# Moving the cross-attention key-weight loads on the SP queue to a fixed slot of every fourth head, within a kernel that splits and stores its weights on chip

A Trainium2 kernel in raw Bass, reviewed for correctness before it was run.

## The reference

~~~python
import numpy as np
import jax
import jax.numpy as jnp
def _softmax(x, axis=-1):
    return jax.nn.softmax(x, axis=axis)
def _gelu(x):
    return jax.nn.gelu(x, approximate=True)
def _silu(x):
    return jax.nn.silu(x)
def _sigmoid(x):
    return jax.nn.sigmoid(x)
def _layernorm(x, axis=-1, eps=1e-05):
    m = jnp.mean(x, axis=axis, keepdims=True)
    v = jnp.var(x, axis=axis, keepdims=True)
    return (x - m) / jnp.sqrt(v + eps)
def _scatter_add(tgt, idx, src, axis=0):
    return tgt.at[idx].add(src)
def _segment_sum(src, seg, n):
    return jax.ops.segment_sum(src, seg, n)
kernel_name = 'mk_decoder_postln_d1_seqx_r8_446e17'
def setup_inputs(seed: int=0):
    np.random.seed(seed)
    _w = jnp.asarray
    def _rec_inputs():
        import jax
        import jax.numpy as jnp
        _rk = jax.random.key(seed)
        x = -0.0003929 + 0.9999 * jax.random.normal(jax.random.fold_in(_rk, 1), (4, 256, 512), jnp.float32)
        _lenS = 256 - jax.random.randint(jax.random.fold_in(_rk, 7), (4,), 0, max(1, 256 // 4) + 1, jnp.int32)
        _lenS2 = 1601 - jax.random.randint(jax.random.fold_in(_rk, 8), (4,), 0, max(1, 1601 // 4) + 1, jnp.int32)
        _ctx_4096P = jax.random.normal(jax.random.fold_in(_rk, 11), (4, 16, 512), jnp.float32)
        _ctx_4096c = jax.random.dirichlet(jax.random.fold_in(_rk, 511), 0.3 * jnp.ones((16,), jnp.float32), (4, 1601))
        _ctx_4096t = jnp.einsum('bsk,bkd->bsd', _ctx_4096c, _ctx_4096P)
        _ctx_4096t = _ctx_4096t * jax.lax.rsqrt(jnp.mean(jnp.square(_ctx_4096t)) + 1e-12) * 0.953939
        ctx_4096 = 2.81802e-05 + 1.00001 * (_ctx_4096t + 0.3 * jax.random.normal(jax.random.fold_in(_rk, 611), (4, 1601, 512), jnp.float32))
        return (x, ctx_4096)
    x, ctx_4096 = _rec_inputs()
    def _L0_attn_setup():
        import jax, jax.numpy as jnp
        import numpy as np
        import math
        D_MODEL = 512
        N_HEADS = 32
        D_HEAD = D_MODEL // N_HEADS
        SEQ = 256
        BATCH = 1
        def rope(x):
            S = x.shape[2]
            D = x.shape[-1]
            theta = 1.0 / 10000.0 ** (jnp.arange(0, D, 2, dtype=jnp.float32) / D)
            ang = jnp.arange(S, dtype=jnp.float32)[:, None] * theta[None, :]
            cos = jnp.cos(ang)
            sin = jnp.sin(ang)
            x_even = x[..., ::2]
            x_odd = x[..., 1::2]
            rot_even = x_even * cos - x_odd * sin
            rot_odd = x_even * sin + x_odd * cos
            return jnp.stack((rot_even, rot_odd), axis=-1).reshape(x.shape)
        key = jax.random.key(seed)
        ks = jax.random.split(key, 9)
        scale = 1.0 / math.sqrt(D_MODEL)
        return {'x': jax.random.normal(ks[0], (BATCH, SEQ, D_MODEL), dtype=jnp.float32), 'Wq': jax.random.normal(ks[1], (D_MODEL, D_MODEL), dtype=jnp.float32) * scale, 'bq': jnp.zeros((D_MODEL,), dtype=jnp.float32), 'Wk': jax.random.normal(ks[2], (D_MODEL, D_MODEL), dtype=jnp.float32) * scale, 'bk': jnp.zeros((D_MODEL,), dtype=jnp.float32), 'Wv': jax.random.normal(ks[3], (D_MODEL, D_MODEL), dtype=jnp.float32) * scale, 'bv': jnp.zeros((D_MODEL,), dtype=jnp.float32), 'Wo': jax.random.normal(ks[4], (D_MODEL, D_MODEL), dtype=jnp.float32) * scale, 'bo': jnp.zeros((D_MODEL,), dtype=jnp.float32)}
    _L0_attn_all = _L0_attn_setup()
    _L0_attn_in = {k: v for k, v in _L0_attn_all.items() if k in ('Wq', 'bq', 'Wk', 'bk', 'Wv', 'bv', 'Wo', 'bo')}
    del _L0_attn_all
    def _L0_xattn_setup():
        import jax, jax.numpy as jnp
        import numpy as np
        HID = 512
        NHEAD = 32
        NKV = 8
        HDIM = 128
        G = NHEAD // NKV
        key = jax.random.key(seed)
        ks = jax.random.split(key, 6)
        s = 0.02
        B, L = (2, 256)
        return {'query': jax.random.normal(ks[0], (B, L, HID), jnp.float32), 'kv': jax.random.normal(ks[1], (B, L, HID), jnp.float32), 'Wq': jax.random.normal(ks[2], (HID, NHEAD * HDIM), jnp.float32) * s, 'bq': jnp.zeros((NHEAD * HDIM,), jnp.float32), 'Wkv': jax.random.normal(ks[3], (HID, 2 * NKV * HDIM), jnp.float32) * s, 'bkv': jnp.zeros((2 * NKV * HDIM,), jnp.float32), 'Wo': jax.random.normal(ks[4], (NHEAD * HDIM, HID), jnp.float32) * s, 'bo': jnp.zeros((HID,), jnp.float32)}
    _L0_xattn_all = _L0_xattn_setup()
    _L0_xattn_in = {k: v for k, v in _L0_xattn_all.items() if k in ('Wq', 'bq', 'Wkv', 'bkv', 'Wo', 'bo')}
    del _L0_xattn_all
    def _L0_ffn_setup():
        import jax, jax.numpy as jnp
        import numpy as np
        N_EXPERTS = 28
        TOP_K = 2
        RANK = 8
        LORA_ALPHA = 16
        SCALING = LORA_ALPHA / RANK
        TEMP = 1.0
        key = jax.random.key(seed)
        ks = jax.random.split(key, 5)
        B, S, D_IN, D_OUT = (4, 256, 512, 512)
        x = jax.random.normal(ks[0], (B, S, D_IN), dtype=jnp.float32)
        base_W = jax.random.normal(ks[1], (D_OUT, D_IN), dtype=jnp.float32) * (1.0 / np.sqrt(D_IN))
        gate_W = jax.random.normal(ks[2], (N_EXPERTS, D_IN), dtype=jnp.float32) * (1.0 / np.sqrt(D_IN))
        lora_A = jax.random.normal(ks[3], (N_EXPERTS, RANK, D_IN), dtype=jnp.float32) * (1.0 / np.sqrt(D_IN))
        lora_B = jax.random.normal(ks[4], (N_EXPERTS, D_OUT, RANK), dtype=jnp.float32) * 0.01
        return {'x': x, 'base_W': base_W, 'gate_W': gate_W, 'lora_A': lora_A, 'lora_B': lora_B}
    _L0_ffn_all = _L0_ffn_setup()
    _L0_ffn_in = {k: v for k, v in _L0_ffn_all.items() if k in ('base_W', 'gate_W', 'lora_A', 'lora_B')}
    del _L0_ffn_all
    return {'x': x, 'ctx_4096': ctx_4096, 'L0_attn_Wq': _L0_attn_in['Wq'], 'L0_attn_bq': _L0_attn_in['bq'], 'L0_attn_Wk': _L0_attn_in['Wk'], 'L0_attn_bk': _L0_attn_in['bk'], 'L0_attn_Wv': _L0_attn_in['Wv'], 'L0_attn_bv': _L0_attn_in['bv'], 'L0_attn_Wo': _L0_attn_in['Wo'], 'L0_attn_bo': _L0_attn_in['bo'], 'L0_xattn_Wq': _L0_xattn_in['Wq'], 'L0_xattn_bq': _L0_xattn_in['bq'], 'L0_xattn_Wkv': _L0_xattn_in['Wkv'], 'L0_xattn_bkv': _L0_xattn_in['bkv'], 'L0_xattn_Wo': _L0_xattn_in['Wo'], 'L0_xattn_bo': _L0_xattn_in['bo'], 'L0_ffn_base_W': _L0_ffn_in['base_W'], 'L0_ffn_gate_W': _L0_ffn_in['gate_W'], 'L0_ffn_lora_A': _L0_ffn_in['lora_A'], 'L0_ffn_lora_B': _L0_ffn_in['lora_B']}
def reference(x, ctx_4096, L0_attn_Wq, L0_attn_bq, L0_attn_Wk, L0_attn_bk, L0_attn_Wv, L0_attn_bv, L0_attn_Wo, L0_attn_bo, L0_xattn_Wq, L0_xattn_bq, L0_xattn_Wkv, L0_xattn_bkv, L0_xattn_Wo, L0_xattn_bo, L0_ffn_base_W, L0_ffn_gate_W, L0_ffn_lora_A, L0_ffn_lora_B):
    import jax
    import jax.numpy as jnp
    def _L0_attn_ref(x, Wq, bq, Wk, bk, Wv, bv, Wo, bo):
        import jax, jax.numpy as jnp
        import numpy as np
        import math
        D_MODEL = 512
        N_HEADS = 32
        D_HEAD = D_MODEL // N_HEADS
        SEQ = 256
        BATCH = 1
        def rope(x):
            S = x.shape[2]
            D = x.shape[-1]
            theta = 1.0 / 10000.0 ** (jnp.arange(0, D, 2, dtype=jnp.float32) / D)
            ang = jnp.arange(S, dtype=jnp.float32)[:, None] * theta[None, :]
            cos = jnp.cos(ang)
            sin = jnp.sin(ang)
            x_even = x[..., ::2]
            x_odd = x[..., 1::2]
            rot_even = x_even * cos - x_odd * sin
            rot_odd = x_even * sin + x_odd * cos
            return jnp.stack((rot_even, rot_odd), axis=-1).reshape(x.shape)
        B, S, _ = x.shape
        def proj(W, b):
            h = x @ W.T + b
            return h.reshape(B, S, N_HEADS, D_HEAD).transpose(0, 2, 1, 3)
        Q = rope(proj(Wq, bq))
        K = rope(proj(Wk, bk))
        V = proj(Wv, bv)
        scores = jnp.einsum('bhqd,bhkd->bhqk', Q, K) / math.sqrt(D_HEAD)
        causal = jnp.tril(jnp.ones((S, S), dtype=bool))
        scores = jnp.where(causal[None, None], scores, jnp.float32(-jnp.inf))
        attn = jax.nn.softmax(scores, axis=-1)
        out = jnp.einsum('bhqk,bhkd->bhqd', attn, V)
        out = out.transpose(0, 2, 1, 3).reshape(B, S, N_HEADS * D_HEAD)
        return out @ Wo.T + bo
    def _L0_xattn_ref(query, kv, Wq, bq, Wkv, bkv, Wo, bo):
        import jax, jax.numpy as jnp
        import numpy as np
        HID = 512
        NHEAD = 32
        NKV = 8
        HDIM = 128
        G = NHEAD // NKV
        B, L, _ = query.shape
        Lk = kv.shape[1]
        scale = jnp.asarray(1.0 / np.sqrt(HDIM), query.dtype)
        q = (query @ Wq + bq).reshape(B, L, NKV, G, HDIM)
        k_, v_ = jnp.split(kv @ Wkv + bkv, 2, axis=-1)
        k = k_.reshape(B, Lk, NKV, HDIM)
        v = v_.reshape(B, Lk, NKV, HDIM)
        scores = jnp.einsum('blkgd,bmkd->bkglm', q, k) * scale
        attn = jax.nn.softmax(scores, axis=-1)
        o = jnp.einsum('bkglm,bmkd->blkgd', attn, v).reshape(B, L, NHEAD * HDIM)
        return o @ Wo + bo
    def _L0_ffn_ref(x, base_W, gate_W, lora_A, lora_B):
        import jax, jax.numpy as jnp
        import numpy as np
        N_EXPERTS = 28
        TOP_K = 2
        RANK = 8
        LORA_ALPHA = 16
        SCALING = LORA_ALPHA / RANK
        TEMP = 1.0
        B, S, D_in = x.shape
        xf = x.reshape(B * S, D_in)
        base = xf @ base_W.T
        logits = xf @ gate_W.T
        top_vals, top_idx = jax.lax.top_k(logits, TOP_K)
        top_probs = jax.nn.softmax(top_vals / TEMP, axis=-1)
        N = xf.shape[0]
        gate_full = jnp.zeros((N, N_EXPERTS), dtype=xf.dtype).at[jnp.arange(N)[:, None], top_idx].add(top_probs)
        h = jnp.einsum('nd,erd->ner', xf, lora_A)
        h = h * (gate_full * SCALING)[:, :, None]
        lora_out = jnp.einsum('ner,eor->no', h, lora_B)
        out = base + lora_out
        return out.reshape(B, S, -1)
    x = _layernorm(x + _L0_attn_ref(x, L0_attn_Wq, L0_attn_bq, L0_attn_Wk, L0_attn_bk, L0_attn_Wv, L0_attn_bv, L0_attn_Wo, L0_attn_bo), axis=-1)
    x = _layernorm(x + _L0_xattn_ref(x, ctx_4096, L0_xattn_Wq, L0_xattn_bq, L0_xattn_Wkv, L0_xattn_bkv, L0_xattn_Wo, L0_xattn_bo), axis=-1)
    x = _layernorm(x + _L0_ffn_ref(x, L0_ffn_base_W, L0_ffn_gate_W, L0_ffn_lora_A, L0_ffn_lora_B), axis=-1)
    return x
_drawn_inputs = setup_inputs
def setup_inputs(seed=0):
    import zlib
    import numpy as np
    out = dict(_drawn_inputs(seed))
    spreads = {'L0_attn_bq': (0.0, 0.521),
     'L0_attn_bk': (0.0, 0.554),
     'L0_attn_bv': (0.0, 0.1),
     'L0_attn_bo': (0.0, 0.1),
     'L0_xattn_bq': (0.0, 0.8),
     'L0_xattn_bkv': (0.0, 0.1),
     'L0_xattn_bo': (0.0, 0.1)}
    factors = {'L0_xattn_Wq': 3.083}
    for name, (base, spread) in spreads.items():
        noise = np.random.default_rng([zlib.crc32(name.encode()), seed]).standard_normal(out[name].shape)
        drawn = base * np.exp(spread * noise) if base else spread * noise
        out[name] = jnp.asarray(drawn.astype(out[name].dtype))
    for name, factor in factors.items():
        out[name] = (out[name] * factor).astype(out[name].dtype)
    return out
~~~

## The kernel before

This version deadlocked:

~~~text
DeadlockException: Deadlock detected!
simulate(): machine quiescent with 5 timeline(s) still parked — deadlock:
  core 0 I-1577: parked on SemWait { wait: SyncWait { sync_type: semaphore, id: 109, ant_name: Some("raw_ld0"), wait_mode: sem_ge_imm, wait_value: Some(304), wait_reg: None }, receive_overhead_ns: 8 }
  core 0 I-16140: parked on SemWait { wait: SyncWait { sync_type: semaphore, id: 168, ant_name: Some("pr_ok"), wait_mode: sem_ge_imm, wait_value: Some(24), wait_reg: None }, receive_overhead_ns: 11 }
  core 0 I-260: parked on SemWait { wait: SyncWait { sync_type: semaphore, id: 153, ant_name: Some("w_st"), wait_mode: sem_ge_imm, wait_value: Some(672), wait_reg: None }, receive_overhead_ns: 0 }
  core 0 I-28840: parked on SemWait { wait: SyncWait { sync_type: semaphore, id: 175, ant_name: Some("oc_ok"), wait_mode: sem_ge_imm, wait_value: Some(3), wait_reg: None }, receive_overhead_ns: 12 }
  core 0 I-6139: parked on SemWait { wait: SyncWait { sync_type: semaphore, id: 166, ant_name: Some("sb_ok"), wait_mode: sem_ge_imm, wait_value: Some(24), wait_reg: None }, receive_overhead_ns: 4 }
  Core 0: SP waits for an instruction of its own.
  Core 0: SP is stuck at I-260 (DMACopy, kernel.py:268): w_st (Sem153) is 608 and must be >= 672. SP I-264 (DMACopy, kernel.py:259) would add 16, but comes 2 instructions after this wait, on the same engine; 121 more instructions would add to it.
[cut]
~~~

Parts that the change does not touch are left out, as marked.

~~~python
from contextlib import ExitStack
import numpy as np
import concourse.bass as bass
from concourse import mybir
F32 = mybir.dt.float32
F32R = mybir.dt.float32r
BF16 = mybir.dt.bfloat16
U32 = mybir.dt.uint32
ALU = mybir.AluOpType
ACT = mybir.ActivationFunctionType
AX = mybir.AxisListType
P = 128
B, S, D = 4, 256, 512
DC = D // P
TB = S // P
NH, DH = 32, 16
HB = P // DH
NM = NH // HB
XH, XKV, XD = 32, 8, 128
G = XH // XKV
NP = XKV // 2
LK = 1601
KT = (LK + P - 1) // P
LAST = LK - (KT - 1) * P
LKP = LK + 1
NE, RANK = 28, 8
ER = NE * RANK
LORA_SCALING = 16 / 8
GA = NE + ER
EPS = 1e-5
NEG = -1.0e30
XSCALE = 1.0 / float(np.sqrt(XD))
SSCALE = 1.0 / float(np.sqrt(DH))
KCH = [(0, 400), (400, 400), (800, 400), (1200, 402)]
CTX_PIECES = [(0, 400), (400, 800), (800, 1200), (1200, LK)]
CTX_N = DC * len(CTX_PIECES)
RING = 2
PH = 4
NHD = 2 * G
NHB = NP * NHD
NSL = (KT + 1) // 2
KEYS = [[(i, LAST if i == KT - 1 else P) for i in (2 * s, 2 * s + 1) if i < KT] for s in range(NSL)]
SCORE, SHIFT, EXP, LOW, VALUE = -13, -4, -3, -2, 0
MAX_TURN, MAX_COL, MAX_ROW, SUM_COL, SUM_ROW, HEAD_SUM, HEAD_END = -6, -5, -4, 5, 6, 7, 8
SLOTS = range(SCORE, NSL * NHB + HEAD_END)
# ... lines 46 to 48 left out
def head_of(g, start):
    h, s = divmod(g - start, NSL)
    return [h] if s == 0 and 0 <= h < NHB else []
FIRST_JOBS = [("K", 0, 0), ("K", 0, 1), ("K", 0, 2), ("K", 0, 3), ("Q", 0, 0)]
LAST_JOBS = [("O", NP - 1, 6), ("O", NP - 1, 7)]
O_SLOTS = [(3, 3, 5), (2, 5, 6), (2, 5, 6), (3, 1, 3)]
def jobs_by_slot():
    jobs = {g: [] for g in SLOTS}
    for i in range(KT):
        jobs[SCORE + i].append(("V", 0, i))
    for p in range(1, NP):
        for i in range(KT):
            jobs[NSL * (NHD * p - 1) + 1 + i * 10 // 12].append(("V", p, i))
    for c in range(1, XKV):
        for j, (head, s) in enumerate(((-3, 4), (-3, 5), (-3, 6), (-2, 1))):
            jobs[NSL * (G * c + head) + s].append(("K", c // 2, c % 2 * len(KCH) + j))
    for h in range(1, NHB):
        jobs[NSL * h + SCORE - 6].append(("Q",) + divmod(h, NHD))
# ... lines 67 to 71 left out
JOBS = jobs_by_slot()
JOB_AT = {j: i for i, j in enumerate(FIRST_JOBS + [j for g in SLOTS for j in JOBS[g]] + LAST_JOBS)}
NJ = len(JOB_AT)
HIGH_AT = {j: i for i, j in enumerate(j for j in JOB_AT if j[0] != "O")}
NHI = len(HIGH_AT)
assert NJ == NP * (2 * len(KCH) + KT + 2 * NHD)
def chunk_of(s):
    return min(min(LK, 2 * P * (s + 1)) - 1, LK - 2) // KCH[0][1]
def last_slot_of(j):
    a, n = KCH[j]
    return min(a + n - 1, LK - 1) // (2 * P)
PIECE_SLOTS = (0, 2, 4)
C_ID, C_HM, C_IOTA, C_EPS, C_BK, C_BV, C_BQ, C_SW, C_EO, C_TAIL, C_ONE = 0, 128, 136, 164, 165, 173, 181, 213, 341, 343, 344
C_N = C_ONE + 1
W_QK = 2 * D + 2
W_PIECES = [w for p in range(NP) for w in
# ... lines 88 to 90 left out
W_N = len(W_PIECES)
W_AT = {w: i for i, w in enumerate(W_PIECES)}
SA_RAW = ["c", "w", "c", "w", "c", "w", "c"]
SA_W = SA_RAW.count("w")
HEAD_W = 3
def raw_at(b, m, i):
    if b == 0:
        return m * len(SA_RAW) + i
    return NM * len(CTX_PIECES) * b + W_N + m * len(CTX_PIECES) + i
def raw_of_weight(k):
    if k < NM * SA_W:
        return raw_at(0, k // SA_W, 2 * (k % SA_W) + 1)
    return NM * len(SA_RAW) + k - NM * SA_W
NSH = NM * HB
QUAD_AT = {0: 0, 3: 1}
# ... lines 106 to 111 left out
def build(nc, x, x_t, ctx_t, ws, wso, wk_in, wv_in, wq_in, wo_in, bo_s, bo_x, wb, wga, wlb, rope, consts, wk2, wv2, wq2, wo2, out, nb=B):
    with ExitStack() as ctx:
        def sb(name, shape, dt=F32, stack=ctx):
            return stack.enter_context(nc.sbuf_tensor(name, shape, dt))
        def sem(name):
            return ctx.enter_context(nc.semaphore(name))
# ... lines 118 to 168 left out
            pt = sb("pt", [P, 2, 384], stack=st)
            nmx = sb("nmx", [P, 3, 2], stack=st)
            sm = sb("sm", [P, 3, 2], stack=st)
            rsm = sb("rsm", [P, 3, 2], stack=st)
            ots = sb("ots", [P, NM, S], stack=st)
            xt = sb("xt", [P, DC, S], stack=st)
        kh = sb("kh", [P, LKP], F32R)
        kl = sb("kl", [P, LKP], F32R)
        qh = sb("qh", [P, G, S], F32R)
        ql = sb("ql", [P, G, S], F32R)
        vh = sb("vh", [P, KT, 2 * P], F32R)
        vl = sb("vl", [P, KT, 2 * P], F32R)
        kept_s = sb("kept_s", [P, 2, KT, S])
        ph = sb("ph", [P, PH, 512], F32R)
        pl = sb("pl", [P, PH, 512], F32R)
        orw = sb("orw", [P, 2, S])
        oh = sb("oh", [P, 4, S], F32R)
        ol = sb("ol", [P, 4, S], F32R)
        xh = sb("xh", [P, DC, S], F32R)
        xl = sb("xl", [P, DC, S], F32R)
        mrow = sb("mrow", [P, 2, S])
        mxa = sb("mxa", [P, 2 * S])
        sua = sb("sua", [P, 2 * S])
        mcol = sb("mcol", [P, TB])
        rs = sb("rs", [P, TB])
        bank = [ctx.enter_context(nc.psum_tensor(f"bank{i}", [P, 512], F32)) for i in range(3)]
        sp4 = ctx.enter_context(nc.psum_tensor("sp4", [P, 4, 512], F32))
        dn = ctx.enter_context(nc.psum_tensor("dn", [P, 512], F32))
        mx, pv = sp4[:, 0:2, :], sp4[:, 2:4, :]
        pj, s_bank, s_turn = bank[0], [bank[1][:, :], bank[2][:, :], mx[:, 0, :], mx[:, 1, :], pv[:, 0, :]], pv[:, 1, :]
        sbank, pbank, mbank = [bank[2][:, :], sp4[:, 0, :]], [sp4[:, 1, :], sp4[:, 2, :]], sp4[:, 3, :]
        c_ld, c_set, phase, passed = (sem(n) for n in ("c_ld", "c_set", "phase", "passed"))
        x_ld, xt_ld, rp_ld, f_ld, stored = (sem(n) for n in ("x_ld", "xt_ld", "rp_ld", "f_ld", "stored"))
        raw_ld = [sem(f"raw_ld{n}") for n in range(2)]
        raw_free, split_hi = sem("raw_free"), sem("split_hi")
        bias_ok, f_res = (sem(n) for n in ("bias_ok", "f_res"))
        ln, ln_sd, xt_ps, xt_ok, xl_ok = (sem(n) for n in ("ln", "ln_sd", "xt_ps", "xt_ok", "xl_ok"))
        f_mm, f_base, f_v, f_e, f_t, f_tc, f_o = (sem(n) for n in ("f_mm", "f_base", "f_v", "f_e", "f_t", "f_tc", "f_o"))
        wqk_ld, wv_ld, wo1_ld, s_qk, s_sw, s_vp = (sem(n) for n in ("wqk_ld", "wv_ld", "wo1_ld", "s_qk", "s_sw", "s_vp"))
        s_qkb, s_rope, s_v, s_vz = (sem(n) for n in ("s_qkb", "s_rope", "s_v", "s_vz"))
        s_qm, s_sc, s_mx, s_exp, s_rs, s_pn = (sem(n) for n in ("s_qm", "s_sc", "s_mx", "s_exp", "s_rs", "s_pn"))
        s_tp, s_ptc, s_pv, s_ot, s_y, s_res = (sem(n) for n in ("s_tp", "s_ptc", "s_pv", "s_ot", "s_y", "s_res"))
        wk_ld, wvx_ld, wo_ld, w_hi, w_st = (sem(n) for n in ("wk_ld", "wvx_ld", "wo_ld", "w_hi", "w_st"))
        wq_ld = [sem(f"wq_ld{n}") for n in range(2)]
        job, job_hi, freed = sem("job"), sem("job_hi"), sem("freed")
        sc_mm, cp_ok, mx_ok, tm_mm, mc_ok, mr_mm, mr_ok = (sem(n) for n in ("sc_mm", "cp_ok", "mx_ok", "tm_mm", "mc_ok", "mr_mm", "mr_ok"))
        sb_ok, ph_ok, pr_ok, pl_ok, su_ok, sx_mm, rs_ok = (sem(n) for n in ("sb_ok", "ph_ok", "pr_ok", "pl_ok", "su_ok", "sx_mm", "rs_ok"))
        pv_mm, rd_mm, oc_ok, nm_ok, oh_ok, ot_ok = (sem(n) for n in ("pv_mm", "rd_mm", "oc_ok", "nm_ok", "oh_ok", "ot_ok"))
        N_CONST = 2 * 16
        N_ROPE = 6
        N_LN = 7
        N_FV = 7 + 4 + 2 * TB + 1 + TB
        def ring(b, *job_):
            return b * NJ + JOB_AT[job_]
        def ring_bank(b, *job_):
            return bank[ring(b, *job_) % RING]
        def jobs_to(b, *job_):
            return b * NJ + JOB_AT[job_] + 1
        def high_to(b, *job_):
            return b * NHI + HIGH_AT[job_] + 1
        block = ctx.enter_context(nc.Block())
        @block.sync
        def _(sp):
            sp.dma_start(cst[:, :], consts).then_inc(c_ld, 16)
            sp.dma_start(box[:, :], bo_x).then_inc(c_ld, 16)
            for s_, n in ((x_ld, 32), (xt_ld, 16), (rp_ld, 16), (f_ld, 48),
                          (wqk_ld, 16), (wv_ld, 16), (wo1_ld, 16), (stored, 16)):
                sp.sem_inc(s_, n)
            def first_weights():
                sp.dma_start(wqk[:, :], ws[0, :, 0:W_QK]).then_inc(wqk_ld, 16)
                sp.dma_start(rp[:, :, :], rope).then_inc(rp_ld, 16)
                sp.dma_start(wv[:, :], ws[0, :, W_QK:W_QK + D]).then_inc(wv_ld, 16)
                sp.dma_start(wos[:, :, :], wso).then_inc(wo1_ld, 16)
                sp.dma_start(bos[:, :], bo_s).then_inc(x_ld, 16)
            def load_raw(r, src, width):
                if r >= 2:
                    sp.wait_ge(raw_free, r - 1)
                sp.dma_start(raw[:, r % 2, 0:width], src).then_inc(raw_ld[r % 2], 16)
            def load_context(b, m, k, r):
                a, z = CTX_PIECES[k]
                load_raw(r, ctx_t[b, m, :, a:z], z - a)
            def load_weight(k):
                kind, i, c = W_PIECES[k]
                src = {"k": wk_in, "v": wv_in, "q": wq_in, "o": wo_in}[kind]
                load_raw(raw_of_weight(k), src[i, :, c * 512:(c + 1) * 512], 512)
            def store_weight(k):
                kind, i, c = W_PIECES[k]
                dst = {"k": wk2, "v": wv2, "q": wq2, "o": wo2}[kind]
                cols = slice(c * 512, (c + 1) * 512)
                sp.wait_ge(w_hi, k + 1)
                sp.dma_start(dst[i, :, 0, cols], hib[:, :].bitcast(F32)).then_inc(w_st, 16)
                sp.wait_ge(raw_free, raw_of_weight(k) + 1)
                sp.dma_start(dst[i, :, 1, cols], lob[:, :].bitcast(F32)).then_inc(w_st, 16)
            def kept(b, *piece):
                if b == 0:
                    sp.wait_ge(w_st, 32 * (W_AT[piece] + 1))
            def load_k(t, kv):
                if t < nb * NP:
                    kept(t // NP, "k", 2 * (t % NP) + kv, 0)
                    sp.dma_start(wk[:, :, :, :].bitcast(F32), wk2[2 * (t % NP) + kv].rearrange("p e (c n) -> p e c n", c=DC)).then_inc(wk_ld, 16)
            def load_v(t):
                if t < nb * NP:
                    kept(t // NP, "v", t % NP, 1)
                    sp.dma_start(wvx[:, :, :, :].bitcast(F32), wv2[t % NP].rearrange("p e (c n) -> p e c n", c=DC)).then_inc(wvx_ld, 16)
            def load_q(n):
                if n < nb * NHB:
                    kept(n // NHB, "q", n % NHB, 0)
                    sp.dma_start(wq[:, n % 2, :, :, :].bitcast(F32),
                                 wq2[n % NHB].rearrange("p e (c n) -> p e c n", c=DC)).then_inc(wq_ld[n % 2], 16)
            def load_o(k):
                if k < nb * NHB // 2:
                    i = k % (NHB // 2)
                    kept(k // (NHB // 2), "o", 2 * i + 1, 0)
                    sp.dma_start(wo[:, :, :, :].bitcast(F32), wo2[2 * i:2 * i + 2].rearrange("n p e d -> p n e d")).then_inc(wo_ld, 16)
            sp.dma_start(xt[:, :, :], x_t[0]).then_inc(xt_ld, 16)
            first_weights()
            sp.dma_start(xres[:, :, :], x[0]).then_inc(x_ld, 16)
            for b in range(nb):
                for m in range(NM):
                    t = b * NM + m
                    if m + 1 < NM:
                        sp.wait_ge(s_qk, at(t, 2, 2))
                        sp.wait_ge(s_qkb, at(t, 2, 2))
                        sp.dma_start(wqk[:, :], ws[m + 1, :, 0:W_QK]).then_inc(wqk_ld, 16)
                        sp.wait_ge(s_vp, at(t, 1, 1))
                        sp.dma_start(wv[:, :], ws[m + 1, :, W_QK:W_QK + D]).then_inc(wv_ld, 16)
                    for k in range(len(CTX_PIECES)):
                        load_context(b, m, k, raw_at(b, m, 2 * k if b == 0 else k))
                        if b == 0:
                            if k:
                                store_weight(m * SA_W + k - 1)
                            if k < SA_W:
                                load_weight(m * SA_W + k)
                if b == 0:
                    load_k(0, 0)
                    load_q(0)
                    load_q(1)
                    load_v(0)
                def used(j):
                    kind, p, i = j
                    if kind == "K" and i % len(KCH) == len(KCH) - 1:
                        c = 2 * p + i // len(KCH) + 1
                        sp.wait_ge(job, jobs_to(b, *j))
                        load_k(b * NP + c // 2, c % 2)
                    elif kind == "Q":
                        sp.wait_ge(job, jobs_to(b, *j))
                        load_q(b * NHB + p * NHD + i + 2)
                    elif kind == "O" and i % 2:
                        sp.wait_ge(job, jobs_to(b, *j))
                        load_o((b * NHB + p * NHD + i + 1) // 2)
                for j in FIRST_JOBS:
                    used(j)
                for g in SLOTS:
                    h, s = divmod(g, NSL)
                    if b == 0 and 0 <= h < NHB and s in PIECE_SLOTS:
                        k = NM * SA_W + HEAD_W * h + PIECE_SLOTS.index(s)
                        if k == NM * SA_W:
                            load_weight(k)
                        if k + 1 < W_N:
                            load_weight(k + 1)
                        if k < W_N:
                            store_weight(k)
                    if b == 0 and (h, s) == (2, 0):
                        load_o(0)
                    if 0 <= h < NHB and h % NHD == 4 and s == 6:
                        sp.wait_ge(job, jobs_to(b, "V", h // NHD, KT - 1))
                        load_v(b * NP + h // NHD + 1)
                    for j in JOBS[g]:
                        used(j)
                sp.wait_ge(sc_mm, (b + 1) * NHB * NSL)
                sp.dma_start(wgat[:, :, :], wga).then_inc(f_ld, 16)
                sp.dma_start(wbt[:, :, :], wb).then_inc(f_ld, 16)
                sp.dma_start(wlbt[:, :, :], wlb).then_inc(f_ld, 16)
                sp.wait_ge(job, (b + 1) * NJ)
                load_o((b + 1) * NHB // 2)
                first_weights()
                sp.wait_ge(f_base, at(b, 1, 1))
                sp.dma_start(xt[:, :, :], x_t[b + 1]).then_inc(xt_ld, 16)
                sp.wait_ge(ln, at(b, 3 * N_LN, 3 * N_LN))
                sp.dma_start(out[b], xres[:, :, :]).then_inc(stored, 16)
                sp.wait_ge(stored, at(b, 16, 16))
                sp.dma_start(xres[:, :, :], x[b + 1]).then_inc(x_ld, 16)
            for load, primed, in_sequence in ((x_ld, 32, 32), (xt_ld, 16, 16), (rp_ld, 16, 16), (wqk_ld, 16, 16 * NM),
                                              (wv_ld, 16, 16 * NM), (wo1_ld, 16, 16)):
                sp.wait_ge(load, primed + nb * in_sequence + (32 if load is x_ld else 16))
        @block.gpsimd
        def _(pool):
            nc.gpsimd.memset(ctxh[:, :, LK:LKP].bitcast(F32), 0.0).then_inc(c_set, 1)
            nc.gpsimd.memset(ctxl[:, :, LK:LKP].bitcast(F32), 0.0).then_inc(c_set, 1)
            nc.gpsimd.memset(identb[:, :], 0.0).then_inc(c_set, 1)
            nc.gpsimd.memset(maskb[:, :, :], 0.0).then_inc(c_set, 1)
            pool.wait_ge(c_set, 4)
            nc.gpsimd.affine_select(out=identb[:, :], in_=identb[:, :], compare_op=ALU.not_equal, fill=1.0,
                                    base=0, pattern=[[-1, P]], channel_multiplier=1).then_inc(c_set, 1)
            nc.gpsimd.affine_select(out=maskb[:, :, :], in_=maskb[:, :, :], compare_op=ALU.is_ge, fill=NEG,
                                    base=0, pattern=[[0, 2], [-1, P]], channel_multiplier=1).then_inc(c_set, 1)
            pool.sem_inc(bias_ok, 2 * TB)
            pool.wait_ge(c_ld, N_CONST)
            pool.sem_inc(ot_ok, 1)
            nc.gpsimd.memset(vx[:, :, :, :], 0.0).then_inc(s_vz, 1)
            def ctx_low_part(b, m, k, r):
                a, z = CTX_PIECES[k]
                pool.wait_ge(split_hi, b * CTX_N + m * len(CTX_PIECES) + k + 1)
                nc.gpsimd.tensor_tensor(ctxl[:, m, a:z], raw[:, r % 2, 0:z - a], ctxh[:, m, a:z],
                                        ALU.subtract).then_inc(raw_free, 1)
            def split_weight(k):
                r = raw_of_weight(k)
                pool.wait_ge(raw_ld[r % 2], 16 * (r // 2 + 1))
                if k:
                    pool.wait_ge(w_st, 32 * k)
                nc.gpsimd.tensor_copy(hib[:, :], raw[:, r % 2, :]).then_inc(w_hi, 1)
                pool.wait_ge(w_hi, k + 1)
                nc.gpsimd.tensor_tensor(lob[:, :], raw[:, r % 2, :], hib[:, :], ALU.subtract).then_inc(raw_free, 1)
            def shift_scores(b, h, s):
                n = b * NHB + h
                i, z = 2 * s, 2 * s + len(KEYS[s])
                pool.wait_ge(mr_ok, n + 1)
                pool.wait_ge(cp_ok, n * NSL + s + 1)
                nc.gpsimd.tensor_tensor(kept_s[:, n % 2, i:z, :], kept_s[:, n % 2, i:z, :],
                                        mrow[:, n % 2, :].unsqueeze(1).broadcast_to([P, z - i, S]), ALU.subtract).then_inc(sb_ok, 1)
            def finish_head(b, h):
                n = b * NHB + h
                p, kv = h // NHD, h % NHD // G
                bias = cst[:, 2 * p + C_BV + kv:2 * p + C_BV + kv + 1]
                o = orw[:, n % 2, :]
                pool.wait_ge(nm_ok, n + 1)
                if n >= 4:
                    pool.wait_ge(job, jobs_to((n - 4) // NHB, "O", *divmod((n - 4) % NHB | 1, NHD)))
                nc.gpsimd.tensor_scalar(o, o, bias, None, ALU.add).then_inc(oh_ok, 1)
                pool.wait_ge(oh_ok, 2 * n + 1)
                nc.gpsimd.tensor_copy(oh[:, n % 4, :], o).then_inc(oh_ok, 1)
                pool.wait_ge(oh_ok, 2 * n + 2)
                nc.gpsimd.tensor_tensor(ol[:, n % 4, :], o, oh[:, n % 4, :], ALU.subtract).then_inc(ot_ok, 1)
            for b in range(nb):
                pool.wait_ge(x_ld, at(b, 32, 32))
                for tb in range(TB):
                    nc.gpsimd.tensor_tensor(xres[:, tb, :], xres[:, tb, :], bos[:, :], ALU.add).then_inc(bias_ok, 1)
                for m in range(NM):
                    for k in range(len(CTX_PIECES)):
                        ctx_low_part(b, m, k, raw_at(b, m, 2 * k if b == 0 else k))
                        if b == 0 and k < SA_W:
                            split_weight(m * SA_W + k)
                pool.wait_ge(xt_ps, at(b, 2 * TB, TB))
                for tb in range(TB):
                    nc.gpsimd.tensor_tensor(xres[:, tb, :], xres[:, tb, :], box[:, :], ALU.add).then_inc(bias_ok, 1)
                for g in SLOTS:
                    for h, s in slot_of(g, SHIFT):
                        shift_scores(b, h, s)
                    for h in head_of(g, HEAD_END):
                        finish_head(b, h)
                    h, s = divmod(g, NSL)
                    if b == 0 and 0 <= h < NHB and s in PIECE_SLOTS:
                        k = NM * SA_W + HEAD_W * h + PIECE_SLOTS.index(s)
                        if k < W_N:
                            split_weight(k)
                finish_head(b, NHB - 1)
                pool.wait_ge(job, (b + 1) * NJ)
                nc.gpsimd.memset(vx[:, :, :, :], 0.0).then_inc(s_vz, 1)
        @block.scalar
        def _(act):
            for s_, n in ((ln_sd, 3), (xt_ok, 4), (f_e, 1), (f_tc, 4), (s_exp, 2 * HB), (s_ptc, HB), (s_ot, 1), (s_qkb, 2), (s_v, 2),
                          ):
                act.sem_inc(s_, n)
            act.wait_ge(c_ld, N_CONST)
            def deviation(b, k):
                act.wait_ge(ln, at(b, 3 * N_LN, N_LN * k + 4))
                nc.scalar.activation(rstd[:, :], mv[:, :, 1], ACT.Sqrt, bias=cst[:, C_EPS:C_EPS + 1]).then_inc(ln_sd, 1)
            def copy_xt(b, k, dst):
                for tb in range(TB):
                    act.wait_ge(xt_ps, at(b, 2 * TB, TB * k + tb + 1))
                    nc.scalar.activation(dst[:, :, tb * P:(tb + 1) * P],
                                         mx[:, tb, :].rearrange("p (c n) -> p c n", c=DC), ACT.Copy).then_inc(xt_ok, 1)
            def high_part(hi, src):
                nc.scalar.activation(hi, src, ACT.Copy).then_inc(split_hi, 1)
            for b in range(nb):
                act.wait_ge(s_vz, b + 1)
                def take_qk(m):
                    t = b * NM + m
                    act.wait_ge(wqk_ld, at(t, 16, 16))
                    act.wait_ge(s_qk, at(t, 2, 2))
                    act.wait_ge(s_sw, at(t, 2, 0))
                    act.wait_ge(s_rope, at(t, N_ROPE, 0))
                    for k in range(2):
                        nc.scalar.activation(qkb[:, k, :], pj[:, k * S:(k + 1) * S], ACT.Identity,
                                             bias=wqk[:, 2 * D + k:2 * D + k + 1]).then_inc(s_qkb, 1)
                def take_v(m):
                    t = b * NM + m
                    act.wait_ge(s_vp, at(t, 1, 1))
                    if t:
                        act.wait_ge(s_pv, at(t, HB, -HB))
                    for tb in range(TB):
                        nc.scalar.activation(vx[:, t % 2, tb, :].rearrange("p (h x) -> p h x", h=HB)[:, :, 0:DH],
                                             pj[:, tb * P:(tb + 1) * P].rearrange("p (h x) -> p h x", h=HB),
                                             ACT.Copy).then_inc(s_v, 1)
                def take_heads(m):
                    act.wait_ge(s_pv, at(b * NM + m, HB, HB))
                    act.wait_ge(wo1_ld, at(b, 16, 16))
                    act.wait_ge(s_y, at(b, 2, 0))
                    nc.scalar.activation(ots[:, m, :], dn[:, 0:S], ACT.Identity, bias=wos[:, m, D:D + 1]).then_inc(s_ot, 1)
                take_qk(0)
                take_v(0)
                for g in range(NSH + 2):
                    m, i = divmod(g, HB)
                    n = b * NSH + g
                    if g < NSH:
                        act.wait_ge(s_mx, at(n, 2, 2) + 2 * (HB - 1))
                        act.wait_ge(s_tp, at(n, 1, -2) + HB - 1)
                        act.wait_ge(s_rs, at(n, 1, -2) + HB - 1)
# ... lines 477 to 480 left out
                    if g >= 2:
                        act.wait_ge(s_tp, at(n - 2, 1, 1) + HB - 1)
                        act.wait_ge(s_pv, at(n - 2, 1, -1) + HB - 1)
                        nc.scalar.activation(pt[:, n % 2, :], s_turn[:, 0:384], ACT.Copy).then_inc(s_ptc, 1)
                    if i == 2 and m:
                        take_heads(m - 1)
                    if i == 3 and m + 1 < NM:
                        take_qk(m + 1)
                    if i == 7 and m + 1 < NM:
                        take_v(m + 1)
                    if i in (1, 3, 5, 7) and m < NM:
                        k = i // 2
                        r = raw_at(b, m, 2 * k if b == 0 else k)
# ... lines 494 to 497 left out
                def job_high(kind, p, i):
                    act.wait_ge(job, jobs_to(b, kind, p, i))
                    src = ring_bank(b, kind, p, i)
                    done = (job_hi, 1)
                    if kind == "K":
                        kv, j = divmod(i, len(KCH))
                        a, n = KCH[j]
                        if b or p or kv:
                            act.wait_ge(sc_mm, (b * NHB + p * NHD + kv * G - 1) * NSL + last_slot_of(j) + 1)
                        nc.scalar.activation(kh[:, a:a + n], src[:, 0:n], ACT.Identity,
                                             bias=cst[:, 2 * p + C_BK + kv:2 * p + C_BK + kv + 1]).then_inc(*done)
                    elif kind == "Q":
                        h = p * NHD + i
                        if b * NHB + h >= G:
                            act.wait_ge(sc_mm, (b * NHB + h - G + 1) * NSL)
                        nc.scalar.activation(qh[:, h % G, :], src[:, 0:S], ACT.Identity,
                                             bias=cst[:, C_BQ + h:C_BQ + h + 1]).then_inc(*done)
                    elif kind == "V":
                        n = LAST if i == KT - 1 else P
                        if b or p:
                            act.wait_ge(pv_mm, (b * NHB + p * NHD - 1) * NSL + i // 2 + 1)
                        nc.scalar.activation(vh[0:n, i, :], src[0:n, 0:2 * P], ACT.Copy).then_inc(*done)
                def keep_scores(h, s):
                    n = b * NHB + h
                    k = n * NSL + s
                    src, dst = sbank[k % 2], kept_s[:, n % 2, 2 * s:2 * s + len(KEYS[s]), :].rearrange("p t q -> p (t q)")
                    act.wait_ge(sc_mm, k + 1)
                    if s == NSL - 1:
# ... lines 526 to 534 left out
                def exponentials(h, s):
                    n = b * NHB + h
                    k, cols = n * NSL + s, S * len(KEYS[s])
                    src = kept_s[:, n % 2, 2 * s:2 * s + len(KEYS[s]), :].rearrange("p t q -> p (t q)")
                    act.wait_ge(sb_ok, k + 1)
                    if k >= PH:
# ... lines 541 to 580 left out
        def _(dve):
# ... lines 582 to 601 left out
            for b in range(nb):
# ... lines 603 to 636 left out
                for g in range(NSH + 1):
# ... lines 638 to 654 left out
                    if m + 1 < NM:
                        if i == 4:
                            turn_products(m + 1, 0)
                        elif i == 5:
                            turn_products(m + 1, 1)
                            turn_sum(m + 1, 0)
                        elif i == 6:
                            turn_sum(m + 1, 1)
                            mask_queries(m + 1)
# ... lines 664 to 668 left out
                def job_low(kind, p, i):
                    src = ring_bank(b, kind, p, i)
                    if kind == "O":
                        tb = i % 2
                        dve.wait_ge(job, jobs_to(b, kind, p, i))
                        if p or i >= 2:
                            dve.wait_ge(freed, ring(b, kind, *divmod(p * NHD + i - 2, NHD)) + RING + 1)
# ... lines 676 to 678 left out
                    if kind == "K":
                        kv, j = divmod(i, len(KCH))
                        a, n = KCH[j]
                        nc.vector.scalar_tensor_tensor(kl[:, a:a + n], src[:, 0:n],
                                                       cst[:, 2 * p + C_BK + kv:2 * p + C_BK + kv + 1],
                                                       kh[:, a:a + n], ALU.add, ALU.subtract).then_inc(freed, 1)
                    elif kind == "Q":
                        h = p * NHD + i
                        nc.vector.scalar_tensor_tensor(ql[:, h % G, :], src[:, 0:S], cst[:, C_BQ + h:C_BQ + h + 1],
# ... lines 688 to 692 left out
                def maximum(h, s):
                    n = b * NHB + h
                    k, cols = n * NSL + s, S * len(KEYS[s])
                    dve.wait_ge(cp_ok, k + 1)
                    if s == 1:
# ... lines 698 to 712 left out
                def low_and_sum(h, s):
                    n = b * NHB + h
                    k, cols = n * NSL + s, S * len(KEYS[s])
                    src = pbank[k % 2][:, 0:cols]
                    dve.wait_ge(pr_ok, k + 1)
# ... lines 718 to 761 left out
                for j in LAST_JOBS:
                    job_low(*j)
                layernorm(b, 1, lambda tb: dve.wait_ge(freed, ring(b, "O", NP - 1, NHD - 2 + tb) + RING + 1))
                fv = [0]
                def step(ins):
# ... lines 767 to 809 left out
        def _(pe):
# ... lines 811 to 823 left out
            for b in range(nb):
# ... lines 825 to 868 left out
                for g in range(NSH + 3):
# ... lines 870 to 877 left out
                    if g >= 3:
# ... lines 879 to 885 left out
                        mm(dn[:, P:S], vx[:, t % 2, 1, heads], pt[:, (n - 3) % 2, S:S + P], False, k == HB - 1).then_inc(s_pv, 1)
                    if m < NM and i == 3:
                        score_quad(m, 1)
                    if m + 1 < NM:
                        if i == 1 or i == 2:
                            project_qk(m + 1, i - 1)
                        elif i == 4:
                            swap_pairs(m + 1)
                        elif i == 6:
                            project_v(m + 1)
                        elif i == 7:
                            score_quad(m + 1, 0)
                pe.wait_ge(s_ot, at(b * NM + (NM - 1), 1, 1))
# ... lines 899 to 903 left out
                pe.wait_ge(s_res, at(b, 2, 2))
                pe.wait_ge(raw_free, raw_at(b, NM - 1, 3 if b else len(SA_RAW) - 1) + 1)
                def scores(h, s):
                    n = b * NHB + h
# ... lines 908 to 914 left out
                    if h % G == 0:
                        pe.wait_ge(freed, ring(b, "K", p, h % NHD // G * len(KCH) + chunk_of(s)) + RING + 1)
                    for e, (i, w) in enumerate(KEYS[s]):
                        dst, keys = sbank[k % 2][0:w, e * S:(e + 1) * S], slice(i * P, i * P + w)
# ... lines 919 to 947 left out
                def run_job(kind, p, i):
# ... lines 949 to 951 left out
                    if kind == "K":
                        kv, j = divmod(i, len(KCH))
                        if j == 0:
                            pe.wait_ge(wk_ld, 16 * (2 * (b * NP + p) + kv + 1))
                        a, n = KCH[j]
                        for c in range(DC):
                            mm(dst[:, 0:n], wk[:, 0, c, :], ctxh[:, c, a:a + n], c == 0, False)
                            mm(dst[:, 0:n], wk[:, 0, c, :], ctxl[:, c, a:a + n], False, False)
                            last = mm(dst[:, 0:n], wk[:, 1, c, :], ctxh[:, c, a:a + n], False, c == DC - 1)
                    elif kind == "Q":
                        n = b * NHB + p * NHD + i
                        pe.wait_ge(wq_ld[n % 2], 16 * (n // 2 + 1))
                        if p == 0 and i == 0:
                            pe.wait_ge(xl_ok, at(b, 2, 2))
                        for c in range(DC):
                            mm(dst[:, 0:S], wq[:, n % 2, 0, c, :], xh[:, c, :], c == 0, False)
                            mm(dst[:, 0:S], wq[:, n % 2, 0, c, :], xl[:, c, :], False, False)
                            last = mm(dst[:, 0:S], wq[:, n % 2, 1, c, :], xh[:, c, :], False, c == DC - 1)
                    elif kind == "V":
                        n = LAST if i == KT - 1 else P
                        if i == 0:
                            pe.wait_ge(wvx_ld, 16 * (b * NP + p + 1))
                        for c in range(DC):
                            keys = slice(i * P, i * P + n)
# ... lines 976 to 978 left out
                    else:
# ... lines 980 to 984 left out
                        for e in range(2):
# ... lines 986 to 988 left out
                            last = mm(dst[:, :], oh[:, o, rows], wo[:, e, 1, :], False, e == 1)
                    last.then_inc(job, 1)
                def weigh(h, s):
                    n, kv = b * NHB + h, h % NHD // G
# ... lines 993 to 1054 left out
_OUT = ((B, TB, P, D), "float32")
def kernel(**inputs):
# ... lines 1057 to 1060 left out
    args = {n: nc.dram_tensor(f"in_{n}", a.shape, mybir.dt.from_np(a.dtype), kind="ExternalInput").ap()
            for n, a in arrays.items()}
    o = nc.dram_tensor("out", (B, P, TB, D), F32, kind="ExternalOutput").ap()
    kept = {"wk2": (XKV, P, 2, D), "wv2": (NP, P, 2, 2 * D), "wq2": (XH, P, 2, D), "wo2": (XH, P, 2, D)}
    halves = {n: nc.dram_tensor(n, shape, F32, kind="Internal").ap() for n, shape in kept.items()}
    build(nc, **args, **halves, out=o)
    r = run_bass_kernel_spmd(nc, [{f"in_{n}": a for n, a in arrays.items()}], core_ids=[0])
    return np.ascontiguousarray(r.results[0]["out"].transpose(0, 2, 1, 3)).reshape(B, S, D)
def lay_out(i):
# ... lines 1070 to 1073 left out
    for m in range(NM):
# ... lines 1075 to 1082 left out
        wso[:, m, 0:D] = i["L0_attn_Wo"].T[rows]
    w = i["L0_xattn_Wkv"].reshape(DC, P, 2, XKV, XD)
    wk_in = c(w[:, :, 0].transpose(2, 1, 0, 3)).reshape(XKV, P, D)
    wv_in = c(w[:, :, 1].reshape(DC, P, NP, 2 * XD).transpose(2, 1, 0, 3)).reshape(NP, P, 2 * D)
    wq_in = c(i["L0_xattn_Wq"].reshape(DC, P, XH, XD).transpose(2, 1, 0, 3)).reshape(XH, P, D)
    wo_in = c(i["L0_xattn_Wo"].reshape(XH, P, D))
# ... lines 1089 to 1106 left out
    consts[:, C_ONE] = 1.0
    consts[:, C_BK:C_BK + XKV] = i["L0_xattn_bkv"][:XKV * XD].reshape(XKV, XD).T
    consts[:, C_BV:C_BV + XKV] = i["L0_xattn_bkv"][XKV * XD:].reshape(XKV, XD).T
    consts[:, C_BQ:C_BQ + XH] = i["L0_xattn_bq"].reshape(XH, XD).T
    again = lambda v: c(np.concatenate([v, v[:1]]))
# ... lines 1112 to 1120 left out
~~~

## The change

The SP queue used to reload the single key-weight buffer `wk` as soon as the last K job of a KV head had run, which asked for a split weight piece that SP itself stores later in program order. The change takes K out of `used`. It loads KV head 1 right after `FIRST_JOBS`, and every later KV head at slot 6 of each head with `h % G == 2`, once the pieces of that head are stored. A wait on the last K job of the current KV head still protects `wk` from being overwritten too early.

~~~diff
--- before.py
+++ after.py
@@ -305,20 +305,17 @@
                     load_q(1)
                     load_v(0)
                 def used(j):
                     kind, p, i = j
-                    if kind == "K" and i % len(KCH) == len(KCH) - 1:
-                        c = 2 * p + i // len(KCH) + 1
-                        sp.wait_ge(job, jobs_to(b, *j))
-                        load_k(b * NP + c // 2, c % 2)
-                    elif kind == "Q":
+                    if kind == "Q":
                         sp.wait_ge(job, jobs_to(b, *j))
                         load_q(b * NHB + p * NHD + i + 2)
                     elif kind == "O" and i % 2:
                         sp.wait_ge(job, jobs_to(b, *j))
                         load_o((b * NHB + p * NHD + i + 1) // 2)
                 for j in FIRST_JOBS:
                     used(j)
+                load_k(b * NP, 1)
                 for g in SLOTS:
                     h, s = divmod(g, NSL)
                     if b == 0 and 0 <= h < NHB and s in PIECE_SLOTS:
                         k = NM * SA_W + HEAD_W * h + PIECE_SLOTS.index(s)
@@ -332,8 +329,16 @@
                         load_o(0)
                     if 0 <= h < NHB and h % NHD == 4 and s == 6:
                         sp.wait_ge(job, jobs_to(b, "V", h // NHD, KT - 1))
                         load_v(b * NP + h // NHD + 1)
+                    if 0 <= h < NHB and h % G == 2 and s == 6:
+                        c = h // G + 1
+                        if c < XKV:
+                            sp.wait_ge(job, jobs_to(b, "K", c // 2, c % 2 * len(KCH) + len(KCH) - 1))
+                        if c + 1 < XKV:
+                            load_k(b * NP + (c + 1) // 2, (c + 1) % 2)
+                        elif c + 1 == XKV:
+                            load_k(b * NP + NP, 0)
                     for j in JOBS[g]:
                         used(j)
                 sp.wait_ge(sc_mm, (b + 1) * NHB * NSL)
                 sp.dma_start(wgat[:, :, :], wga).then_inc(f_ld, 16)
~~~

## The check

The check is the build for the chip, then a run in the instruction-level simulator with its race detector on. The run must end, and the outputs must be finite and agree with the reference within bounds. The ways it can end:

A. it passes
B. a data race: two accesses to the same memory (SBUF, PSUM or DRAM) that nothing orders, a PSUM bank conflict among them
C. a semaphore race: a wait that different increments can meet, or an increment or clear that is not ordered with a wait and can change what the wait sees
D. deadlock or hang: instructions wait on each other for ever, whether the build finds the cycle, the simulator stops, or the run times out
E. NaN or inf turns up in an output or on the way
F. wrong values: finite, but they differ from the reference by more than the check allows
G. a read of memory that was never written or still holds another tile's data, or an access out of bounds
H. the build refuses the kernel: no space, an operand or instruction that the hardware rules do not allow, or a check of the builder such as low-precision accumulation
I. the chip stops the program with an error

## The review, before the run

**The old cycle.** The failing wait was `w_st >= 672`, which is piece 20 (`32 * 21`). SP reached it at slot (2,1). By then it had stored pieces up to `12 + 3*2 + 0 = 18`, so 19 pieces and 608. Piece 20 is stored at slot (2,4). The new load sits at (2,6), when 21 pieces are stored, so this cycle is gone.

**Load sequence.** KV head 0 is loaded up front and 1 after `FIRST_JOBS`. Heads h = 2, 6, …, 22 load 2…7, and h = 26 loads KV head 0 of the next batch. h = 30 gives c = 8 and does nothing. That makes eight loads per batch, matching PE's `16 * (2 * (b * NP + p) + kv + 1)`. Safe.

**Reuse of `wk`.** `load_k(b * NP, 1)` has no wait of its own. The preceding `used(("Q", 0, 0))` waits for job count 5, and K jobs 0 to 3 are counts 1 to 4. Later loads wait for the last K job of c. One load is in flight at a time. Safe.

**Lead time.** The load of c+1 is issued at (4c-2, 6) and first used at (4c+1, 4). The awaited K job is in PE slot (4c-2, 1). No new cycle.

**Other kept pieces.** At (4c-2, 6), 9+12c pieces are stored, or all `W_N` of them once that count is reached.
- Even KV heads need index 20, 40 or 60, which is met.
- Odd ones need an in-group offset of at most 12. The first group's odd piece was already met with 12 stored, so its offset is at most 11.
- `load_q(8)` at (3,2) sees 23 pieces stored, so the first Q piece of a group needs offset at most 2.
- `load_v(1)` at (4,6) sees 27, so the second V piece needs offset at most 6.

The order k, q, q, v, v would satisfy both limits; k, k, v, v, q would deadlock at (3,2). The list is not shown. The initial load order and the V slot suggest the first.

**DRAM halves.** Batch 0 waits on `w_st` before each load, and later batches follow in SP program order. Shapes and rearranges match. Safe.

**The end of the Pool loop.** The old run stopped near head 2, so this code has never been reached.
- `SLOTS` is `range(-13, 7*32 + 8)`, so g goes up to 231.
- `head_of(225, HEAD_END)` computes `divmod(225 - 8, 7) = (31, 0)` and returns head 31. The loop therefore calls `finish_head(b, 31)`.
- After the loop stands `finish_head(b, NHB - 1)`, which is head 31 again.

In batch 0 the first call brings `ot_ok` to 1 + 32 = 33. With a priming of 1 and one increment per head, that is the count that should release PE's last O jobs (PE's wait line is not shown).

The second call waits only for `nm_ok >= 32` and for O job (3,3), both already past. It then adds the bias to `orw` again and rewrites `oh[:, 3, :]` and `ol[:, 3, :]`. O jobs (3,6) and (3,7) read those slots on PE. Pool waits for `job >= (b + 1) * NJ` only after this second call, so nothing orders the write against the read.

The counts drift too. `oh_ok` is 64 after the first call, so the second call's waits for 63 and 64 are already met. In batch 1, head 32 waits for 65 while `oh_ok` stands at 66 before its first increment. The copy is no longer held behind the add that feeds it. The Trainium skill's GPSIMD reference says consecutive Pool instructions are not a barrier between the cores, and the kernel itself guards this pair. `ot_ok` runs one ahead per batch, so PE can read `oh` a head early.

If nothing flagged this, head 31 could receive its value bias twice.

**Least trusted place:** the trailing `finish_head(b, NHB - 1)`. Second is the unseen order of `W_PIECES` against `load_q(8)`.

Chances: A 10%, B 58%, C 3%, D 20%, E 1%, F 5%, G 1%, H 1%, I 1%.

Forecast: B

## The result

The version failed with a data race.

~~~text
RaceCondition: Single-core race (core 0)
READ(orw) without proper synchronization with prior op WRITE(orw) which is Pool instruction #513, but this READ is only synchronized with Pool instructions through #511.
Prior Instruction I-2685 :  PL TensorScalarPtr wait:S[job]>=144 out=[dt.float32@orw_set+256:[[512, 128], [1, 256]]] in=[dt.float32@orw_set+256:[[512, 128], [1, 256]], dt.float32@cst_set+180:[[345, 128], [1, 1]]] op0=AluOpType.add reverse0=False op1=AluOpType.bypass reverse1=False apply_transpose=False is_tensor_scalar_addr=False is_scalar_tensor_tensor=False is_tensor_tensor_scan=False negate_second_output=False  update:S[oh_ok]++1
Current Instruction I-2687 :  PL TensorCopy wait:S[oh_ok]>=63 out=[dt.float32r@oh_set+768:[[1024, 128], [1, 256]]] in=[dt.float32@orw_set+256:[[512, 128], [1, 256]]]  update:S[oh_ok]++1
~~~

## The repair

A later version passed the same check. Against the failing version:

~~~diff
--- before.py
+++ after.py
@@ -36,19 +36,19 @@
 CTX_N = DC * len(CTX_PIECES)
 RING = 2
 PH = 4
 NHD = 2 * G
 NHB = NP * NHD
 NSL = (KT + 1) // 2
 KEYS = [[(i, LAST if i == KT - 1 else P) for i in (2 * s, 2 * s + 1) if i < KT] for s in range(NSL)]
 SCORE, SHIFT, EXP, LOW, VALUE = -13, -4, -3, -2, 0
 MAX_TURN, MAX_COL, MAX_ROW, SUM_COL, SUM_ROW, HEAD_SUM, HEAD_END = -6, -5, -4, 5, 6, 7, 8
-SLOTS = range(SCORE, NSL * NHB + HEAD_END)
+SLOTS = range(SCORE, NSL * (NHB - 1) + HEAD_END + 1)
 def slot_of(g, start):
     h, s = divmod(g - start, NSL)
     return [(h, s)] if 0 <= h < NHB else []
 def head_of(g, start):
     h, s = divmod(g - start, NSL)
     return [h] if s == 0 and 0 <= h < NHB else []
 FIRST_JOBS = [("K", 0, 0), ("K", 0, 1), ("K", 0, 2), ("K", 0, 3), ("Q", 0, 0)]
 LAST_JOBS = [("O", NP - 1, 6), ("O", NP - 1, 7)]
 O_SLOTS = [(3, 3, 5), (2, 5, 6), (2, 5, 6), (3, 1, 3)]
@@ -420,19 +420,18 @@
                     for h, s in slot_of(g, SHIFT):
                         shift_scores(b, h, s)
                     for h in head_of(g, HEAD_END):
                         finish_head(b, h)
                     h, s = divmod(g, NSL)
                     if b == 0 and 0 <= h < NHB and s in PIECE_SLOTS:
                         k = NM * SA_W + HEAD_W * h + PIECE_SLOTS.index(s)
                         if k < W_N:
                             split_weight(k)
-                finish_head(b, NHB - 1)
                 pool.wait_ge(job, (b + 1) * NJ)
                 nc.gpsimd.memset(vx[:, :, :, :], 0.0).then_inc(s_vz, 1)
         @block.scalar
         def _(act):
             for s_, n in ((ln_sd, 3), (xt_ok, 4), (f_e, 1), (f_tc, 4), (s_exp, 2 * HB), (s_ptc, HB), (s_ot, 1), (s_qkb, 2), (s_v, 2),
                           ):
                 act.sem_inc(s_, n)
             act.wait_ge(c_ld, N_CONST)
             def deviation(b, k):
~~~

## Which parts matter

Each of these was run through the same check:

- only the part of the repair at lines 45 to 45 (from `SLOTS = range(SCORE, NSL * NHB + HEAD_END)`) of the failing version: failed with a data race, as before
- only the part of the repair at lines 429 to 429 (from `finish_head(b, NHB - 1)`) of the failing version: passed the check

## Why

**The fault.** The Pool program finishes head 31 twice in every batch.

- `SLOTS = range(SCORE, NSL * NHB + HEAD_END)` is `range(-13, 232)` with NSL = 7, NHB = 32 and HEAD_END = 8.
- At g = 225, `head_of(g, HEAD_END)` takes `divmod(225 - 8, 7)`, which is (31, 0), and returns `[31]`. The loop then calls `finish_head(b, 31)`.
- After the loop stands `finish_head(b, NHB - 1)`, which is the same call again.

**From the arithmetic to the message.** The message names head 31 of batch 0.

- `oh_ok>=63` is `2 * n + 1` with n = 31.
- `orw_set+256` is `n % 2` = 1, and `oh_set+768` is `n % 4` = 3.
- Column 180 of `cst` is `2 * p + C_BV + kv` with p = 3 and kv = 1.
- `job>=144` is the O job (3,3): NJ is 148, and (3,6) and (3,7) are left for `LAST_JOBS`.

It must be the second call. When the first call starts, 31 heads have put `oh_ok` at 62. Its add makes 63, its copy waits for 63 and makes 64, and its subtract waits for 64. There each wait can be met only by the instruction it guards against.

In the second call the add takes `oh_ok` from 64 to 65, but the copy still waits for 63. That value was reached by the first call's add, so the copy is not ordered behind the new add on `orw`. The reported limit "through #511" fits: if Pool counts these instructions one by one, the second add is #513, the first subtract #512 and the first copy #511. The first copy is the last instruction any Pool wait had covered.

**Relation to the change.** The change moves only SP's `wk` loads. The double call already stood in the version before, which stopped much earlier. Its wait for `sb_ok` 24 is `n * NSL + s + 1` with n = 3 and s = 2, in head 3. The change removed that deadlock, and the run then reached the Pool fault. The passing runs keep the change as it stands.

**The repair.**

- Deleting the trailing `finish_head(b, NHB - 1)` alone passes. It is a cure, because head 31 is then finished once, and `oh_ok` and `ot_ok` again rise by two and by one per head.
- Shortening `SLOTS` alone fails as before. The new range ends at 7 * 31 + 9 = 226, so g = 225 stays in and the loop still finishes head 31 before the trailing call does. The edit only drops slots 226 to 231. Apart from `JOBS[g]`, whose O entries are left out, every use of them shown above yields nothing: the head index is past 31, or, in `head_of(g, HEAD_END)`, it is 31 with a remainder other than 0.

**Not settled.** PE's waits on `ot_ok` are left out, so how far its last O jobs overlap the second call is not shown. The run stopped at the first race, so the wrong values and the batch 1 drift were not seen. Keeping the trailing call and cutting `SLOTS` to end before 225 should also finish head 31 once, provided no left-out line needs slot 225: not run.

## On a chip

By the code it can do harm: the second call adds the value bias to `orw` again and rewrites slot 3 of `oh` and `ol` before Pool waits for the last O jobs, and it leaves `oh_ok` two and `ot_ok` one too high for the next batch. The reported add and copy may be less dangerous by themselves, since both work on the same partitions and the Trainium skill's "GPSIMD Engine Reference" describes stale reads between consecutive Pool instructions where a different core wrote the data. No chip run is shown.

## The review in hindsight

The review chose the right letter and the right place. The deciding step was to follow the Pool program past the region where the old run had stopped and to put numbers into `head_of(225, HEAD_END)`, which showed head 31 being finished inside the loop and again after it. Its count "`oh_ok` is 64 after the first call, so the second call's waits for 63 and 64 are already met" is the mechanism of the message.

Two points are loose. For batch 0 it stressed the write to `oh` against PE's read, and it stated the broken add-to-copy order only for batch 1. By its own count that order already fails within the second call of batch 0, which is what the tool reported.

It also leaned on the rule that consecutive Pool instructions are not a barrier between cores. That rule concerns data written by a different core, while here the add and the copy cover the same partitions. The lost semaphore order stands without it.

The doubt about `W_PIECES` against `load_q(8)` was fairly marked as resting on unseen lines. The passing runs, which keep the new SP loads, closed it.

## What to carry to other kernels

When a change removes a deadlock, read the code behind the old stopping point as new code, because the run that stopped had not reached it. Where a slot loop is followed by an epilogue call, put the last slot numbers into the helper and see whether the loop already does that work. A body run twice on one engine with the same absolute semaphore targets, and no count lowered in between, finds its waits already met, so the order they gave is lost, and the counts it raises run ahead.
